# A change to a kernel

A Trainium2 kernel in Tile for eight cores. Each change is traced through the code before it is run; then its result is given, and at the end why.

## The inputs

From the reference program:

~~~python
kernel_name = 'mk_macaron_d1_jaxref_r4_939477'
_drawn_inputs = setup_float32
def setup_float32(seed: int=0):
    np.random.seed(seed)
    _w = jnp.asarray
    def _L0_attn_setup():
        import jax, jax.numpy as jnp
        import numpy as np
        B, N, D, H = (2, 512, 256, 8)
        DH = D // H
        key = jax.random.key(0)
        k0, k1, k2 = jax.random.split(key, 3)
        s = 1.0 / np.sqrt(D).astype(np.float32)
        return {'x': jax.random.normal(k0, (B, N, D), dtype=jnp.float32), 'w_qkv': jax.random.normal(k1, (3 * D, D), dtype=jnp.float32) * s, 'b_qkv': jnp.zeros((3 * D,), dtype=jnp.float32), 'w_o': jax.random.normal(k2, (D, D), dtype=jnp.float32) * s, 'b_o': jnp.zeros((D,), dtype=jnp.float32)}
    _L0_attn_in = _L0_attn_setup()
    def _L0_ffn_setup():
        import jax, jax.numpy as jnp
        import numpy as np
        from functools import partial
        HEADS = 16
        EPS = 1e-12
        def _l2_normalize(z):
            n = jnp.linalg.norm(z, axis=-1, keepdims=True)
            return z / jnp.maximum(n, EPS)
        key = jax.random.key(0)
        kx, kq, kk, kv, ko, kf = jax.random.split(key, 6)
        B, S, D, L = (2, 512, 256, 256)
        scale = 0.02
        return {'x': jax.random.normal(kx, (B, S, D), dtype=jnp.float32), 'Wq': jax.random.normal(kq, (D, L), dtype=jnp.float32) * scale, 'Wk': jax.random.normal(kk, (D, L), dtype=jnp.float32) * scale, 'Wv': jax.random.normal(kv, (D, L), dtype=jnp.float32) * scale, 'Wo': jax.random.normal(ko, (L, D), dtype=jnp.float32) * scale, 'Wff': jax.random.normal(kf, (D, D), dtype=jnp.float32) * scale}
    _L0_ffn_in = _L0_ffn_setup()
    _d = {'L0_attn_x': _L0_attn_in['x'], 'L0_attn_w_qkv': _L0_attn_in['w_qkv'], 'L0_attn_b_qkv': _L0_attn_in['b_qkv'], 'L0_attn_w_o': _L0_attn_in['w_o'], 'L0_attn_b_o': _L0_attn_in['b_o'], 'L0_ffn_Wq': _L0_ffn_in['Wq'], 'L0_ffn_Wk': _L0_ffn_in['Wk'], 'L0_ffn_Wv': _L0_ffn_in['Wv'], 'L0_ffn_Wo': _L0_ffn_in['Wo'], 'L0_ffn_Wff': _L0_ffn_in['Wff']}
    _x0 = _d['L0_attn_x']
    _d['L0_attn_x'] = jax.random.normal(jax.random.fold_in(jax.random.key(0), 1), (8, 1024, 256), dtype=_x0.dtype)
    del _x0
    return _d
def setup_float32(seed=0):
    import zlib
    import numpy as np
    out = dict(_drawn_inputs(seed))
    spreads = {'L0_attn_b_qkv': (0.0, 0.1), 'L0_attn_b_o': (0.0, 0.8)}
    factors = {'L0_ffn_Wq': 8.0, 'L0_ffn_Wk': 8.0}
    for name, (base, spread) in spreads.items():
        noise = np.random.default_rng([zlib.crc32(name.encode()), seed]).standard_normal(out[name].shape)
        drawn = base * np.exp(spread * noise) if base else spread * noise
        out[name] = jnp.asarray(drawn.astype(out[name].dtype))
    for name, factor in factors.items():
        out[name] = (out[name] * factor).astype(out[name].dtype)
    return out
def setup_inputs():
    return {k: jnp.asarray(v).astype(jnp.bfloat16) for k, v in setup_float32(0).items()}
~~~

## The kernel

This version passes the check below.

~~~python
from contextlib import ExitStack, contextmanager
import concourse.bass as bass
from concourse import mybir
from concourse.libnrt import PhysicalAddress
from concourse.replica_groups import get_dma_mask_from_physical, logical_to_physical_core_id
from concourse.masks import make_identity
BF = mybir.dt.bfloat16
F32 = mybir.dt.float32
I32 = mybir.dt.int32
AF = mybir.ActivationFunctionType
ALU = mybir.AluOpType
AX = mybir.AxisListType
ET = mybir.EngineType
NT = 8
D = 256
H = 16
DH = 16
LN_EPS = 1e-5
L2_EPS2 = 1e-24
S60 = float(2**60)
S26 = float(2**26)
SAFE = (60.0 * 16.0) ** 2
LAG = 11
class Plan:
    def __init__(self, banks):
        self.ops, self.writers, self.users, self.banks, self.rings = [], {}, {}, banks, {}
        self.at = {}
    def op(self, engs, fn, reads=(), writes=(), alloc=None):
        o = dict(engs=engs, fn=fn, deps=[], alloc=alloc, n=len(self.ops), at=max([self.at.get(k, 0.0) for k in reads], default=0.0))
        for k in reads:
            o["deps"] += [w for w in self.writers.get(k, []) if w not in o["deps"]]
        for k in writes:
            self.writers.setdefault(k, []).append(o["n"])
        for k in (*reads, *writes):
            self.users.setdefault(k, []).append(o["n"])
        if alloc:
            self.rings.setdefault(alloc[1], []).append(alloc[0])
        self.ops.append(o)
    def issue(self, free=None):
        ops, n = self.ops, len(self.ops)
        tailc = [0.0] * n
        for o in reversed(ops):
            tailc[o["n"]] += min(o["engs"].values())
            for d in o["deps"]:
                tailc[d] = max(tailc[d], tailc[o["n"]] + 0.15)
        t = {e: 0.0 for e in "PAVG"}
        t.update(free or {})
        end, where, ring, todo, out = {}, {}, {}, set(range(n)), []
        while todo:
            best = {}
            for i in sorted(todo):
                o = ops[i]
                if any(d not in end for d in o["deps"]):
                    continue
                ready0 = o["at"]
                if o["alloc"]:
                    r = ring.get(o["alloc"][1], [])
                    m = len(r) - self.banks[o["alloc"][1]]
                    if o["alloc"][0] != self.rings[o["alloc"][1]][len(r)]:
                        continue
                    if m >= 0:
                        us = self.users[r[m]]
                        if any(u not in end for u in us):
                            continue
                        ready0 = max(ready0, max(end[u] for u in us) + 0.15)
                cand = None
                for e, c in o["engs"].items():
                    st = max(t[e], ready0)
                    for d in o["deps"]:
                        same = where[d] == e
                        lat = (0.0 if e == "P" else 0.13) if same else (0.2 if where[d] == "P" else 0.17)
                        st = max(st, end[d] + lat)
                    if cand is None or st + c < cand[0] + cand[2]:
                        cand = (st, e, c)
                best.setdefault(cand[1], []).append((cand[0], -tailc[i], i, cand[2]))
            pick = None
            for e, cs in best.items():
                lo = min(c[0] for c in cs)
                c = min((c for c in cs if c[0] <= lo + 0.1), key=lambda c: (c[1], c[0]))
                if pick is None or c[0] < pick[0]:
                    pick = (c[0], e, c[2], c[3])
            st, e, i, c = pick
            todo.remove(i)
            end[i], where[i] = st + c, e
            t[e] = st + c
            if ops[i]["alloc"]:
                ring.setdefault(ops[i]["alloc"][1], []).append(ops[i]["alloc"][0])
            out.append((st, len(out), i, e))
        for st, _, i, e in sorted(out):
            ops[i]["fn"](e)
def input_shard_spec():
    return {"L0_attn_x": (("core_a", "core_b", "hbm"), None, None)}
def kernel(tc, ins, outs):
    nc = tc.nc
    x_in = ins["L0_attn_x"]
    out = outs[0]
    with (
        tc.sbuf_pool(name="const", bufs=1) as cp,
        tc.sbuf_pool(name="big", bufs=1) as bp,
        tc.sbuf_pool(name="work", bufs=3) as wp,
        tc.sbuf_pool(name="pp", bufs=14) as ppool,
    ):
        pools = {}
        x0 = bp.tile([128, NT, D], BF, name="x0")
        xv = x_in.rearrange("o (p t) d -> (o p) t d", t=NT)
        nc.sync.dma_start(out=x0[:, 0:2, :], in_=xv[:, 0:2, :])
        nc.scalar.dma_start(out=x0[:, 2:4, :], in_=xv[:, 2:4, :])
        nc.sync.dma_start(out=x0[:, 4:6, :], in_=xv[:, 4:6, :])
        nc.scalar.dma_start(out=x0[:, 6:8, :], in_=xv[:, 6:8, :])
        def load_w(name, eng):
            t = cp.tile([128, 2, D], BF, name=name)
            eng.dma_start(out=t[:], in_=ins[name].rearrange("(c p) l -> p c l", p=128))
            return t
        wk = load_w("L0_ffn_Wk", nc.gpsimd)
        wq = load_w("L0_ffn_Wq", nc.gpsimd)
        wv = load_w("L0_ffn_Wv", nc.sync)
        wo = load_w("L0_ffn_Wo", nc.sync)
        wff = load_w("L0_ffn_Wff", nc.sync)
        wqkv = cp.tile([128, 6, D], BF, name="wqkv")
        nc.sync.dma_start(out=wqkv[:], in_=ins["L0_attn_w_qkv"].rearrange("(c p) l -> p c l", p=128))
        w_o = load_w("L0_attn_w_o", nc.sync)
        brow = cp.tile([128, 768], BF, name="brow")
        borow = cp.tile([128, 2, D], BF, name="borow")
        neghalf = cp.tile([128, NT], F32, name="neghalf")
        nc.gpsimd.memset(neghalf[:], -0.5)
        ident = cp.tile([128, 128], BF, name="ident")
        make_identity(nc, ident[:])
        nc.vector.memset(brow[:].bitcast(I32), 0)
        nc.vector.memset(borow[:].rearrange("p a b -> p (a b)").bitcast(I32), 0)
        nc.sync.dma_start(out=brow[0:1, :], in_=ins["L0_attn_b_qkv"][0:768].unsqueeze(0))
        for i in range(2):
            nc.sync.dma_start(out=borow[0:1, i, :], in_=ins["L0_attn_b_o"][0:256].unsqueeze(0))
        msk16 = cp.tile([128, 8], F32, name="msk16")
        msk32 = cp.tile([128, 4], F32, name="msk32")
        def head_masks(e):
            nc.vector.tensor_reduce(msk16[:], ident[:].rearrange("p (h e) -> p h e", e=16), AX.X, ALU.add)
            nc.vector.tensor_reduce(msk32[:], ident[:].rearrange("p (h e) -> p h e", e=32), AX.X, ALU.add)
        tiny = cp.tile([128, 1], F32, name="tiny")
        nc.vector.memset(tiny[:], 0.0)
        tout = cp.tile([128, 1], F32, name="tout")
        gsel = cp.tile([128, 2, H], BF, name="gsel")
        ones16 = cp.tile([16, 1], F32, name="ones16")
        erow = cp.tile([128, 128], BF, name="erow")
        mask = cp.tile([128, 2, 4, 32], BF, name="mask")
        xa = bp.tile([128, NT, 264], BF, name="xa")
        urow = cp.tile([128, D], BF, name="urow")
        def late_consts():
            nc.gpsimd.memset(gsel[:], 0.0)
            for g in range(2):
                nc.gpsimd.tensor_copy(gsel[:, g, 8 * g : 8 * g + 8], msk16[:])
            nc.gpsimd.memset(ones16[:], 1.0)
            nc.gpsimd.memset(erow[:], 0.0)
            nc.gpsimd.memset(erow[0:1, :], 1.0)
            for c in range(2):
                nc.gpsimd.tensor_copy(mask[:, c], msk32[:].unsqueeze(2).to_broadcast([128, 4, 32]))
            nc.gpsimd.memset(xa[:, :, D : D + 1], 1.0)
            nc.gpsimd.memset(urow[:], 0.0)
        def S_tile():
            return pools["S"].tile([128, 2, 512], F32, name="S")
        def M_tile(dt=F32, n=512):
            return pools["M"].tile([128, n], dt, name="M")
        @contextmanager
        def bank_pools(**banks):
            with ExitStack() as stack:
                for tag, n in banks.items():
                    pools[tag] = stack.enter_context(tc.psum_pool(name=f"banks_{tag}", bufs=n))
                yield Phase(banks)
        def bank(tag, dt=F32):
            return pools[tag].tile([128, 512], dt, name=tag)
        @contextmanager
        def attention_pools():
            with tc.psum_pool(name="sps", bufs=3) as a, tc.psum_pool(name="aps", bufs=1) as b, tc.psum_pool(name="mps", bufs=1) as c:
                pools.update(S=a, A=b, M=c)
                yield
        def cpy(eng, dst, src):
            if eng is nc.scalar:
                nc.scalar.activation(dst, src, AF.Copy)
            else:
                eng.tensor_copy(dst, src)
        def table(func):
            nc.scalar.activation(tout[:], tiny[:], func)
        table(AF.Exp)
        wT = cp.tile([128, 2, 3, D], BF, name="wT")
        woT = cp.tile([128, 2, D], BF, name="woT")
        wcat = cp.tile([128, 2, 512], BF, name="wcat")
        woTT = cp.tile([128, 2, D], BF, name="woTT")
        bP = cp.tile([128, 3, D], BF, name="bP")
        nbk = cp.tile([128, D], BF, name="nbk")
        bkB = cp.tile([128, D], F32, name="bkB")
        bqf = cp.tile([128, 2], F32, name="bqf")
        def prep_wt(dc):
            ps = M_tile(BF, 1024)
            for ic in range(6):
                nc.tensor.transpose(ps[:, ic * 128 : (ic + 1) * 128], wqkv[:, ic, dc * 128 : (dc + 1) * 128], ident[:])
            for s in range(3):
                nc.vector.tensor_copy(
                    wT[:, dc, s, :].rearrange("p (h e) -> p h e", e=32), ps[:, s * 256 : s * 256 + 256].rearrange("p (e h) -> p h e", h=8)
                )
        def prep_wo():
            ps = M_tile(BF, 1024)
            for jc in range(2):
                for oc in range(2):
                    nc.tensor.transpose(ps[:, (jc * 2 + oc) * 128 : (jc * 2 + oc + 1) * 128], w_o[:, oc, jc * 128 : (jc + 1) * 128], ident[:])
            for mc in range(2):
                for lc in range(2):
                    i = 4 + mc * 2 + lc
                    nc.tensor.transpose(ps[:, i * 128 : (i + 1) * 128], wo[:, lc, mc * 128 : (mc + 1) * 128], ident[:])
            nc.vector.tensor_copy(woT[:].rearrange("p c n -> p (c n)"), ps[:, 0:512])
            nc.vector.tensor_copy(woTT[:].rearrange("p c n -> p (c n)"), ps[:, 512:1024])
        def prep_wcat():
            ps = M_tile()
            for lc in range(2):
                for mc in range(2):
                    nc.tensor.matmul(ps[:, lc * 256 : lc * 256 + 256], woTT[:, mc, lc * 128 : (lc + 1) * 128], wff[:, mc, :], start=mc == 0, stop=mc == 1)
            nc.vector.tensor_scalar(wcat[:, :, 0:D], ps[:].rearrange("p (c n) -> p c n", c=2), S26, None, ALU.mult)
            nc.gpsimd.tensor_copy(wcat[:, :, D:512], wo[:])
        def prep_bias():
            for s in range(3):
                nc.gpsimd.tensor_copy(bP[:, s, :].rearrange("p (h e) -> p h e", e=32), brow[:, s * 256 : s * 256 + 256].rearrange("p (e h) -> p h e", h=8))
            nc.gpsimd.tensor_scalar(nbk[:], bP[:, 1, :], 1024.0, None, ALU.mult)
        def prep_bias2():
            ps = M_tile()
            nc.tensor.matmul(ps[:, 0:256], erow[:], bP[:, 1, :], start=True, stop=True)
            for c in range(2):
                nc.tensor.matmul(ps[:, 256 + c : 257 + c], bP[:, 0, c * 128 : c * 128 + 128], erow[:, 0:1], start=True, stop=True)
            nc.vector.tensor_copy(bkB[:], ps[:, 0:256])
            nc.vector.tensor_copy(bqf[:], ps[:, 256:258])
        def rsqrt(dst, src, n):
            nc.gpsimd.tensor_tensor(dst, src, neghalf[:, 0:n], ALU.pow)
        xnT = bp.tile([128, 2, 1024], BF, name="xnT")
        qP = bp.tile([128, 2, 1024], BF, name="qP")
        kP = bp.tile([128, 2, 1024], BF, name="kP")
        kTz = bp.tile([128, H, 1024], BF, name="kTz")
        v = bp.tile([128, NT, H, DH], BF, name="v")
        z = bp.tile([128, NT, H, DH], BF, name="z")
        zT = bp.tile([128, 2, 1024], BF, name="zT")
        sq = bp.tile([128, 2, 2, 1024], BF, name="sq")
        def hsl(half):
            return slice(half * 512, half * 512 + 512)
        def proj(ps, w, g, half):
            for dc in range(2):
                nc.tensor.matmul(ps, w[:, dc, g * 128 : (g + 1) * 128], xnT[:, dc, hsl(half)], start=dc == 0, stop=dc == 1)
        def k_mask(h, eng, cols=slice(0, 1024)):
            if eng is nc.gpsimd:
                nc.gpsimd.tensor_scalar(kTz[:, h, cols], kP[:, h // 8, cols], msk16[:, h % 8 : h % 8 + 1], 0.0, ALU.mult, ALU.add)
            else:
                nc.vector.tensor_scalar(kTz[:, h, cols], kP[:, h // 8, cols], msk16[:, h % 8 : h % 8 + 1], None, ALU.mult)
        def v_blocks(t0):
            ps = M_tile()
            for i in range(2):
                for dc in range(2):
                    nc.tensor.matmul(ps[:, i * 256 : (i + 1) * 256], xnT[:, dc, (t0 + i) * 128 : (t0 + i + 1) * 128], wv[:, dc, :], start=dc == 0, stop=dc == 1)
            nc.vector.tensor_copy(v[:, t0 : t0 + 2].rearrange("p t h d -> p t (h d)"), ps[:].rearrange("p (t n) -> p t n", t=2))
        def proj1(w, dst, half, g=1):
            ps = M_tile()
            proj(ps[:], w, g, half)
            nc.vector.tensor_copy(dst[:, g, hsl(half)], ps[:])
        def proj0(w, dst, half):
            proj1(w, dst, half, 0)
        def attention(flag, hooks):
            mx = wp.tile([16, 2, 2], F32, name="mx")
            def squares(g):
                for j, src in enumerate((qP, kP)):
                    nc.gpsimd.tensor_tensor(sq[:, j, g, :], src[:, g, :], src[:, g, :], ALU.mult)
            def head_max(j, half):
                ps = M_tile()
                for g in range(2):
                    nc.tensor.matmul(ps[0:16, :], gsel[:, g, :], sq[:, j, g, hsl(half)], start=g == 0, stop=g == 1)
                nc.vector.tensor_reduce(mx[:, j, half : half + 1], ps[0:16, :], AX.X, ALU.max)
            def flag_set():
                mm = wp.tile([16, 2], F32, name="mm")
                nc.vector.tensor_tensor(mm[:], mx[:, :, 0], mx[:, :, 1], ALU.max)
                ok = wp.tile([16, 1], F32, name="ok")
                nc.vector.tensor_tensor(ok[:], mm[:, 0:1], mm[:, 1:2], ALU.mult)
                nc.vector.tensor_scalar(ok[:], ok[:], SAFE, None, ALU.is_le)
                return ok
            def flag_out():
                ps = M_tile()
                nc.tensor.matmul(ps[0:1, 0:1], oks[0][:], ones16[:], start=True, stop=True)
                nc.vector.tensor_copy(flag[:], ps[0:1, 0:1])
            def zT_early():
                ps = M_tile(BF, 1024)
                zf = z[:].rearrange("p t h d -> p t (h d)")
                for t in range(NT):
                    nc.tensor.transpose(ps[:, t * 128 : (t + 1) * 128], zf[:, t, 0:128], ident[:])
                nc.vector.tensor_copy(zT[:, 0, :], ps[:])
            oks = []
            todo = {
                0: [lambda: v_blocks(0)],
                1: [lambda: proj0(wk, kP, 1)],
                3: [lambda: v_blocks(2)],
                5: [lambda: k_mask(0, nc.vector, hsl(1)), lambda: [k_mask(h, nc.gpsimd, hsl(1)) for h in range(1, 4)]],
                7: [lambda: v_blocks(4)],
                9: [lambda: [k_mask(h, nc.gpsimd) for h in range(4, 8)]],
                11: [lambda: v_blocks(6)],
                18: [lambda: proj1(wk, kP, 0)],
                23: [lambda: proj1(wk, kP, 1)],
                28: [lambda: proj1(wq, qP, 0)],
                33: [lambda: proj1(wq, qP, 1), lambda: [k_mask(h, nc.gpsimd) for h in range(8, 16)]],
                36: [lambda: squares(0)],
                40: [lambda: squares(1)],
                72: [lambda: head_max(0, 0)],
                76: [lambda: head_max(0, 1)],
                80: [lambda: head_max(1, 0)],
                84: [lambda: head_max(1, 1)],
                88: [lambda: oks.append(flag_set())],
                96: [flag_out],
                100: [zT_early],
            }
            for k_, f in hooks.items():
                todo.setdefault(k_, []).append(f)
            tiles = [(g, kb, h) for g in range(4) for kb in range(8) for h in range(4)]
            acc, Ps, vss, dens = {}, {}, {}, {}
            def av(j):
                g, kb, h = tiles[j]
                if kb == 0 and h == 0:
                    acc[0] = pools["A"].tile([128, NT, 4, DH], F32, name="acc")
                a = acc[0]
                P, vs = Ps.pop(j), vss[j // 4]
                for qb in range(NT):
                    nc.tensor.matmul(
                        a[:, qb, h, :], P[:, qb * 128 : (qb + 1) * 128], vs[:, h, :], start=kb == 0 and h == 0 and qb == 0, stop=kb == 7, skip_group_check=True
                    )
                if kb == 7 and h == 3:
                    cpy(nc.scalar if g == 3 else nc.vector, z[:, :, 4 * g : 4 * g + 4, :], a[:])
            n = len(tiles)
            done = 0
            def sums(i):
                g, kb, h = tiles[i]
                last = i >= n - 4
                (den, rd), vs = dens[i // 4], vss[i // 4]
                P = Ps[i]
                if i < n - 3:
                    junk = wp.tile([128, 512], BF, name="junk")
                    nc.vector.tensor_tensor_reduce(junk[:], P[:, 0:512], P[:, 512:1024], 1.0, 0.0, ALU.add, ALU.add, den[:, h : h + 1])
                hs = slice(h, h + 1) if last else slice(0, 4)
                if last or h == 3:
                    nc.vector.reciprocal(rd[:, hs, 0], den[:, hs])
                    hn = hs.stop - hs.start
                    nc.vector.tensor_tensor(
                        vs[:, hs, :], v[:, kb, 4 * g + hs.start : 4 * g + hs.stop, :], rd[:, hs, :].to_broadcast([128, hn, DH]), ALU.mult
                    )
            for i in range(n):
                g, kb, h = tiles[i]
                hd = 4 * g + h
                S = S_tile()
                for half in range(2):
                    nc.tensor.matmul(S[:, half, :], kTz[:, hd, kb * 128 : (kb + 1) * 128], qP[:, hd // 8, hsl(half)], start=True, stop=True)
                P = ppool.tile([128, 1024], BF, name="P")
                Ps[i] = P
                if h == 0:
                    dens[i // 4] = (wp.tile([128, 4], F32, name="den"), wp.tile([128, 4, 1], F32, name="rd"))
                    vss[i // 4] = wp.tile([128, 4, DH], BF, name="vs", bufs=5)
                nc.scalar.activation(
                    P[:], S[:].rearrange("p a b -> p (a b)"), AF.Exp, scale=1.0 / 16.0, accum_out=dens[i // 4][0][:, h : h + 1] if i >= n - 3 else None
                )
                lag = LAG if i < n - 24 else max(8, LAG - (i - (n - 24)) // 3)
                if i == n - 1:
                    lag = 4
                while done <= i - lag:
                    av(done)
                    done += 1
                for f in todo.get(i, []):
                    f()
                if i >= 3:
                    sums(i - 3)
            table(AF.Gelu)
            for i in range(n - 3, n):
                sums(i)
            fv = nc.values_load(flag[0:1, 0:1], min_val=0, max_val=16)
            with tc.If(fv != 16, preferred_fallthrough_block=False):
                redo([Ps[j] for j in range(done, n)], [vss[j] for j in range(done // 4, n // 4)], acc[0])
            for j in range(done, n):
                av(j)
        def redo(pending_P, pending_vs, acc3):
            with tc.For_i(0, 2) as g2:
                with tc.For_i(0, 8) as hh:
                    h = g2 * 8 + hh
                    acc = M_tile()[:, 0 : NT * DH].rearrange("p (t d) -> p t d", d=DH)
                    for kb in range(8):
                        S = S_tile()
                        for half in range(2):
                            nc.tensor.matmul(
                                S[:, half, :],
                                kTz[:].rearrange("p h n -> p (h n)")[:, bass.ds(h * 1024 + kb * 128, 128)],
                                qP[:].rearrange("p g n -> p (g n)")[:, bass.ds(g2 * 1024 + half * 512, 512)],
                                start=True,
                                stop=True,
                            )
                        Sf = S[:].rearrange("p a b -> p (a b)")
                        nm = wp.tile([128, 1], F32, name="nm")
                        nc.vector.tensor_reduce(nm[:], Sf, AX.X, ALU.max, negate=True)
                        nc.vector.tensor_scalar(nm[:], nm[:], 1.0 / 16.0, None, ALU.mult)
                        P = sq[:, kb % 2, (kb // 2) % 2, :]
                        den = wp.tile([128, 1], F32, name="dn")
                        nc.scalar.activation(P, Sf, AF.Exp, bias=nm[:], scale=1.0 / 16.0, accum_out=den[:])
                        rd = wp.tile([128, 1], F32, name="rd1")
                        nc.vector.reciprocal(rd[:], den[:])
                        vs = wp.tile([128, DH], BF, name="vs1")
                        nc.vector.tensor_scalar(vs[:], v[:].rearrange("p t h d -> p (t h d)")[:, bass.ds(h * DH + kb * D, DH)], rd[:], None, ALU.mult)
                        for qb in range(NT):
                            nc.tensor.matmul(
                                acc[:, qb, :], P[:, qb * 128 : (qb + 1) * 128], vs[:], start=kb == 0 and qb == 0, stop=kb == 7, skip_group_check=True
                            )
                    zc = wp.tile([128, NT, DH], BF, name="zc")
                    nc.vector.tensor_copy(zc[:], acc)
                    zv = z[:].rearrange("p t h d -> p t (h d)")
                    nc.vector.tensor_copy(zv[:, :, bass.ds(h * DH, DH)], zc[:])
            zf = z[:].rearrange("p t h d -> p t (h d)")
            ps = M_tile(BF, 1024)
            for t in range(NT):
                nc.tensor.transpose(ps[:, t * 128 : (t + 1) * 128], zf[:, t, 0:128], ident[:])
            nc.vector.tensor_copy(zT[:, 0, :], ps[:])
            for P in pending_P:
                nc.vector.memset(P[:].bitcast(I32), 0)
            for vs in pending_vs:
                nc.vector.memset(vs[:], 0.0)
            nc.vector.tensor_copy(acc3[:], z[:, :, 12:16, :])
            table(AF.Gelu)
        E = dict(A=nc.scalar, V=nc.vector, G=nc.gpsimd)
        junk_as = [cp.tile([128, D], BF, name=f"junk_a{i}") for i in range(2)]
        uniq = [0, 0]
        def junk_a():
            uniq[1] += 1
            return junk_as[uniq[1] % 2][:]
        def T(shape, dt=F32):
            uniq[0] += 1
            return bp.tile(shape, dt, name=f"w{uniq[0]}")
        class Phase(Plan):
            def __init__(self, banks):
                super().__init__(banks)
                self.b = {}
            def take(self, key, tag, dt=F32):
                if key not in self.b:
                    self.b[key] = bank(tag, dt)
                return self.b[key]
            def pe(self, cost, fn, key, tag, reads, dt=F32, first=True):
                def go(e):
                    fn(self.take(key, tag, dt))
                self.op({"P": cost}, go, reads, [key], (key, tag) if first else None)
            def ln_stats(self, xt, j, name, style, sums=None):
                src = [f"{name}{2 * j}", f"{name}{2 * j + 1}"]
                nm, rs, ve = T([128, 2]), T([128, 2]), T([128, 2])
                if style == "V":
                    mv, sts = T([128, 2, 2]), [T([128, 6]), T([128, 6])]
                    for i in range(2):
                        self.op({"V": 0.335}, lambda e, i=i: nc.vector.bn_stats(sts[i][:], xt[:, 2 * j + i, :]), [src[i]], [f"{name}st{2 * j + i}"])
                        self.op({"V": 0.075}, lambda e, i=i: nc.vector.bn_aggr(mv[:, i, :], sts[i][:]), [f"{name}st{2 * j + i}"], [f"{name}mv{j}"])
                    self.op({"V": 0.07}, lambda e: nc.vector.tensor_scalar(ve[:], mv[:, :, 1], LN_EPS, None, ALU.add), [f"{name}mv{j}"], [f"{name}ve{j}"])
                    self.op({"V": 0.07}, lambda e: nc.vector.tensor_scalar(nm[:], mv[:, :, 0], -1.0, None, ALU.mult), [f"{name}mv{j}"], [f"{name}nm{j}"])
                else:
                    ss = T([128, 2])
                    if sums is None:
                        sums = T([128, NT])
                        for i in range(2):
                            self.op(
                                {"A": 0.36},
                                lambda e, i=i: nc.scalar.activation(junk_a(), xt[:, 2 * j + i, :], AF.Copy, accum_out=sums[:, 2 * j + i : 2 * j + i + 1]),
                                [src[i]],
                                [f"{name}su{j}"],
                            )
                    self.op(
                        {"V": 0.07},
                        lambda e: nc.vector.tensor_scalar(nm[:], sums[:, 2 * j : 2 * j + 2], -1.0 / 256, None, ALU.mult),
                        [*src, f"{name}su{j}"],
                        [f"{name}nm{j}"],
                    )
                    for i in range(2):
                        self.op(
                            {"A": 0.493},
                            lambda e, i=i: nc.scalar.activation(
                                junk_a(), xt[:, 2 * j + i, :], AF.Square, bias=nm[:, i : i + 1], accum_out=ss[:, i : i + 1]
                            ),
                            [src[i], f"{name}nm{j}"],
                            [f"{name}ss{j}"],
                        )
                    self.op(
                        {"V": 0.07}, lambda e: nc.vector.tensor_scalar(ve[:], ss[:], 1.0 / 256, LN_EPS, ALU.mult, ALU.add), [f"{name}ss{j}"], [f"{name}ve{j}"]
                    )
                self.op({"G": 0.664}, lambda e: rsqrt(rs[:], ve[:], 2), [f"{name}ve{j}", f"{name}rs{j - 1}"], [f"{name}rs{j}"])
                return nm, rs
            def ln_scale(self, xt, j, name, st, dst, out, costs):
                nm, rs = st
                nb = T([128, 2])
                for i in range(2):
                    t = 2 * j + i
                    def go(e, i=i, t=t):
                        if e == "V":
                            nc.vector.tensor_scalar(dst(t), xt[:, t, :], nm[:, i : i + 1], rs[:, i : i + 1], ALU.add, ALU.mult)
                        elif e == "G":
                            nc.gpsimd.tensor_tensor(nb[:, i : i + 1], nm[:, i : i + 1], rs[:, i : i + 1], ALU.mult)
                            nc.gpsimd.tensor_scalar(dst(t), xt[:, t, :], rs[:, i : i + 1], nb[:, i : i + 1], ALU.mult, ALU.add)
                        else:
                            nc.gpsimd.tensor_tensor(nb[:, i : i + 1], nm[:, i : i + 1], rs[:, i : i + 1], ALU.mult)
                            nc.scalar.activation(dst(t), xt[:, t, :], AF.Identity, bias=nb[:, i : i + 1], scale=rs[:, i : i + 1])
                    self.op(costs, go, [f"{name}{t}", f"{name}nm{j}", f"{name}rs{j}"], [f"{out}{t}"])
            def transposes(self, key, src, out, t):
                for dc in range(2):
                    k = f"{key}{t // 4}{dc}"
                    def go(ps, dc=dc):
                        o = (t % 4) * 128
                        nc.tensor.transpose(ps[:, o : o + 128], src(t)[:, dc * 128 : (dc + 1) * 128], ident[:])
                    self.pe(0.11, go, k, "T", [f"{out}{t}"], BF, first=k not in self.users)
            def T_evac(self, key, dst, out, half):
                for dc in range(2):
                    k = f"{key}{half}{dc}"
                    self.op({"V": 0.331, "A": 0.478}, lambda e, dc=dc, k=k: cpy(E[e], dst[:, dc, hsl(half)], self.b[k][:]), [k], [f"{out}{half}"])
            def enter(self):
                for t in range(NT):
                    self.transposes("tpn", xn_of, "xn", t)
                    if t % 4 == 3:
                        half = t // 4
                        self.T_evac("tpn", xnT, "xnT", half)
                        for w, dst, nm in ((wk, kP, "k"), (wq, qP, "q")):
                            if nm == "k" and half:
                                continue
                            key = f"p{nm}{half}"
                            self.pe(0.86, lambda ps, w=w, half=half: proj(ps[:], w, 0, half), key, "B", [f"xnT{half}"])
                            self.op(
                                {"A": 0.48, "V": 0.6},
                                lambda e, key=key, dst=dst, half=half: cpy(E[e], dst[:, 0, hsl(half)], self.b[key][:]),
                                [key],
                                [f"{nm}P{half}"],
                            )
                for h in range(4):
                    self.op({"V": 0.263}, lambda e, h=h: k_mask(h, E[e], hsl(0)), ["kP0", "msk"], [f"km{h}"])
            def ffn(self, xt, xo, name, sums=None):
                zf = z[:].rearrange("p t h d -> p t (h d)")
                self.at["z"] = 0.8
                for half in range(2):
                    def tz(ps, half=half):
                        for i in range(4):
                            nc.tensor.transpose(ps[:, i * 128 : (i + 1) * 128], zf[:, 4 * half + i, 128:256], ident[:])
                    self.pe(0.43, tz, f"tz{half}", "T", ["z"], BF)
                    self.op(
                        {"A": 0.478, "V": 0.331},
                        lambda e, half=half: cpy(E[e], zT[:, 1, hsl(half)], self.b[f"tz{half}"][:]),
                        [f"tz{half}"],
                        [f"zT{half}"],
                    )
                for j in range(4):
                    kz, ky = f"z{name}{j}", f"y{name}{j}"
                    def mm(ps, c, o, j=j):
                        for i in range(2):
                            t = 2 * j + i
                            nc.tensor.matmul(
                                ps[:, i * 256 : (i + 1) * 256],
                                zT[:, c, t * 128 : (t + 1) * 128],
                                wcat[:, c, o : o + D],
                                start=c == 0 and i == 0,
                                stop=c == 1,
                                skip_group_check=True,
                            )
                    for key, tag, o in ((ky, "B", 0), (kz, "C", D)):
                        self.pe(0.43, lambda ps, mm=mm, o=o: mm(ps, 0, o), key, tag, [])
                        self.op({"P": 0.43}, lambda e, mm=mm, o=o, key=key: mm(self.b[key], 1, o), [key, f"zT{j // 2}"], [key + "+"])
                    mvy, ssz, sts = T([128, 2, 2]), T([128, 2]), [T([128, 6]), T([128, 6])]
                    t1, m2, r = T([128, 2]), T([128, 2]), T([128, 2])
                    p = f"{name}{j}."
                    for i in range(2):
                        c = slice(i * 256, (i + 1) * 256)
                        self.op(
                            {"A": 0.357},
                            lambda e, i=i, c=c, kz=kz, ssz=ssz: nc.scalar.activation(junk_a(), self.b[kz][:, c], AF.Square, accum_out=ssz[:, i : i + 1]),
                            [kz + "+"],
                            [p + "ssz"],
                        )
                        self.op({"V": 0.331}, lambda e, i=i, c=c, ky=ky, sts=sts: nc.vector.bn_stats(sts[i][:], self.b[ky][:, c]), [ky + "+"], [p + f"st{i}"])
                        self.op({"V": 0.075}, lambda e, i=i, sts=sts, mvy=mvy: nc.vector.bn_aggr(mvy[:, i, :], sts[i][:]), [p + f"st{i}"], [p + "mv"])
                    self.op(
                        {"V": 0.07},
                        lambda e, m2=m2, mvy=mvy: nc.vector.tensor_tensor(m2[:], mvy[:, :, 0], mvy[:, :, 0], ALU.mult),
                        [p + "mv"],
                        [p + "m2a"],
                    )
                    self.op(
                        {"V": 0.07},
                        lambda e, t1=t1, ssz=ssz: nc.vector.tensor_scalar(t1[:], ssz[:], L2_EPS2, S60 * L2_EPS2 / 256, ALU.max, ALU.mult),
                        [p + "ssz"],
                        [p + "t1"],
                    )
                    self.op(
                        {"V": 0.07},
                        lambda e, m2=m2, mvy=mvy: nc.vector.tensor_tensor(m2[:], m2[:], mvy[:, :, 1], ALU.add),
                        [p + "m2a"],
                        [p + "m2"],
                    )
                    self.op(
                        {"V": 0.07},
                        lambda e, m2=m2, t1=t1: nc.vector.scalar_tensor_tensor(t1[:], m2[:], 256.0, t1[:], ALU.mult, ALU.max),
                        [p + "m2", p + "t1"],
                        [p + "p"],
                    )
                    self.op({"G": 0.664}, lambda e, r=r, t1=t1: rsqrt(r[:], t1[:], 2), [p + "p", f"{name}{j - 1}.r"], [p + "r"])
                    for i in range(2):
                        t = 2 * j + i
                        gl = T([128, D], BF)
                        c = slice(i * 256, (i + 1) * 256)
                        self.op(
                            {"A": 0.358},
                            lambda e, i=i, c=c, ky=ky, gl=gl, r=r: nc.scalar.activation(gl[:], self.b[ky][:, c], AF.Gelu, scale=r[:, i : i + 1]),
                            [ky + "+", p + "r"],
                            [f"gl{t}"],
                        )
                        self.op(
                            {"V": 0.335},
                            lambda e, t=t, gl=gl: nc.vector.scalar_tensor_tensor(
                                xo[:, t, :], gl[:], 0.5, xt[:, t, :], ALU.mult, ALU.add, accum_out=None if sums is None else sums[:, t : t + 1]
                            ),
                            [f"gl{t}"],
                            [f"{name}{t}"],
                        )
        order = tc.manual_schedule(engines={ET.PE, ET.Activation, ET.DVE, ET.Pool})
        order.__enter__()
        def xn_of(t):
            return xa[:, t, 0:D]
        with bank_pools(B=3, T=4) as ph:
            for t in range(NT):
                ph.at[f"x{t}"] = 0.35 * (t // 2)
            ph.op({"V": 0.4}, head_masks, [], ["msk"])
            for j in range(4):
                st = ph.ln_stats(x0, j, "x", "A" if j == 3 else "V")
                ph.ln_scale(x0, j, "x", st, xn_of, "xn", {"V": 0.256, "G": 0.8})
            ph.enter()
            ph.issue()
        with attention_pools():
            flag = wp.tile([1, 1], I32, name="flag", bufs=2)
            attention(
                flag,
                {
                    28: late_consts,
                    40: lambda: prep_wt(0),
                    46: lambda: prep_wt(1),
                    52: prep_wo,
                    58: prep_wcat,
                    62: prep_bias,
                    90: prep_bias2,
                },
            )
        x1 = bp.tile([128, NT, D], F32, name="x1")
        x2 = bp.tile([128, NT, D], F32, name="x2")
        s1 = bp.tile([128, NT], F32, name="s1")
        s2 = bp.tile([128, NT], F32, name="s2")
        xaT = bp.tile([128, 2, 1024], BF, name="xaT")
        qlT = bp.tile([128, 2, 1024], BF, name="qlT")
        Cs = cp.tile([128, 2, 257], BF, name="Cs")
        sc = cp.tile([128, 2], F32, name="sc")
        T1s = cp.tile([128, 2, D], BF, name="T1s")
        VKm = cp.tile([128, 256], BF, name="VKm")
        A = cp.tile([128, 2, D], BF, name="A")
        with bank_pools(B=4, C=2, T=2) as ph:
            ph.ffn(x0, x1, "x1_", s1)
            for j in range(4):
                st = ph.ln_stats(x1, j, "x1_", "V" if j == 3 else "A", s1)
                ph.ln_scale(x1, j, "x1_", st, xn_of, "xa", {"V": 0.33, "G": 0.8})
            count = [0, 0]
            for t in range(NT):
                for c in range(2):
                    def gram(ps, t=t, c=c):
                        nc.tensor.matmul(ps[:, 0:257], xa[:, t, c * 128 : (c + 1) * 128], xa[:, t, 0:257], start=count[c] == 0, stop=count[c] == 7)
                        count[c] += 1
                    ph.pe(0.215, gram, f"C{c}", "C", [f"xa{t}"], first=t == 0)
                ph.transposes("tpa", xn_of, "xa", t)
            def project_q(half):
                for ic in range(2):
                    def qmm(ps, half=half, ic=ic):
                        for dc in range(2):
                            nc.tensor.matmul(ps[:], wT[:, dc, 0, ic * 128 : (ic + 1) * 128], xaT[:, dc, hsl(half)], start=dc == 0, stop=dc == 1)
                    def qev(e, half=half, ic=ic):
                        ps, dst = ph.b[f"Q{half}{ic}"], qlT[:, ic, hsl(half)]
                        if e == "A":
                            nc.scalar.activation(dst, ps[:], AF.Identity, bias=bqf[:, ic : ic + 1])
                        else:
                            nc.vector.tensor_scalar(dst, ps[:], bqf[:, ic : ic + 1], None, ALU.add)
                    ph.pe(0.86, qmm, f"Q{half}{ic}", "B", [f"xaT{half}"])
                    ph.op({"A": 0.571, "V": 0.658}, qev, [f"Q{half}{ic}"], [f"qlT{half}"])
            for half in range(2):
                ph.T_evac("tpa", xaT, "xaT", half)
            project_q(0)
            for c in range(2):
                ph.op({"V": 0.4} if c == 0 else {"A": 0.32}, lambda e, c=c: (cpy(E[e], Cs[:, c, :], ph.b[f"C{c}"][:, 0:257]), cpy(E[e], sc[:, c : c + 1], ph.b[f"C{c}"][:, 256:257])), [f"C{c}"], ["Cs"])
            def t1mm(ps):
                for c in range(2):
                    for dc in range(2):
                        nc.tensor.matmul(ps[:, c * 256 : c * 256 + 256], Cs[:, dc, c * 128 : (c + 1) * 128], wT[:, dc, 1, :], start=dc == 0, stop=dc == 1)
            ph.pe(0.6, t1mm, "T1", "B", ["Cs"])
            for c in range(2):
                ph.op(
                    {"V": 0.396},
                    lambda e, c=c: nc.vector.scalar_tensor_tensor(
                        T1s[:, c, :], bkB[:], sc[:, c : c + 1], ph.b["T1"][:, c * 256 : c * 256 + 256], ALU.mult, ALU.add
                    ),
                    ["T1"],
                    ["T1s"],
                )
            def umm(ps):
                for dc in range(2):
                    nc.tensor.matmul(ps[0:1, 0:256], Cs[:, dc, 256:257], wT[:, dc, 1, :], start=dc == 0, stop=False)
                nc.tensor.matmul(ps[0:1, 0:256], erow[:, 0:1], nbk[:], start=False, stop=True)
            ph.pe(0.65, umm, "U", "B", ["Cs"])
            ph.op({"A": 0.27}, lambda e: cpy(E[e], urow[0:1, :], ph.b["U"][0:1, 0:256]), ["U"], ["urow"])
            project_q(1)
            def vkmm(ps):
                for c in range(2):
                    cs = slice(c * 128, c * 128 + 128)
                    for dc in range(2):
                        nc.tensor.matmul(ps[:, cs], wT[:, dc, 2, cs], T1s[:, dc, cs], start=dc == 0, stop=False)
                    nc.tensor.matmul(ps[:, cs], bP[:, 2, cs], urow[:, cs], start=False, stop=True)
            ph.pe(0.66, vkmm, "VK", "B", ["T1s", "urow"])
            ph.op(
                {"V": 0.335}, lambda e: nc.vector.tensor_tensor(VKm[:], ph.b["VK"][:, 0:256], mask[:].rearrange("p c a b -> p (c a b)"), ALU.mult), ["VK"], ["VKm"]
            )
            for c in range(2):
                ph.pe(
                    0.22,
                    lambda ps, c=c: nc.tensor.matmul(ps[:, 0:256], VKm[:, c * 128 : (c + 1) * 128], woT[:, c, :], start=True, stop=True),
                    f"A{c}",
                    "B",
                    ["VKm"],
                )
                ph.op({"V": 0.331, "A": 0.265}, lambda e, c=c: cpy(E[e], A[:, c, :], ph.b[f"A{c}"][:, 0:256]), [f"A{c}"], ["A"])
            for k in range(4):
                def delta(ps, k=k):
                    nc.tensor.matmul(ps[:], erow[:], borow[:].rearrange("p a b -> p (a b)"), start=True, stop=False, skip_group_check=True)
                    for i in range(2):
                        t = 2 * k + i
                        for ic in range(2):
                            nc.tensor.matmul(
                                ps[:, i * 256 : (i + 1) * 256], qlT[:, ic, t * 128 : (t + 1) * 128], A[:, ic, :], start=False, stop=ic == 1, skip_group_check=True
                            )
                ph.pe(1.2, delta, f"D{k}", "C", ["A", f"qlT{k // 2}"])
                for i in range(2):
                    t = 2 * k + i
                    ph.op(
                        {"V": 0.335},
                        lambda e, k=k, i=i, t=t: nc.vector.scalar_tensor_tensor(
                            x2[:, t, :], ph.b[f"D{k}"][:, i * 256 : (i + 1) * 256], 1.0, x1[:, t, :], ALU.mult, ALU.add, accum_out=s2[:, t : t + 1]
                        ),
                        [f"D{k}", f"x1_{t}"],
                        [f"x2_{t}"],
                    )
            for j in range(4):
                st = ph.ln_stats(x2, j, "x2_", "V" if j == 3 else "A", s2)
                ph.ln_scale(x2, j, "x2_", st, xn_of, "xn", {"V": 0.33, "G": 0.8})
            ph.op({"A": 1.4}, lambda e: table(AF.Exp), ["x1_ss2", "gl7"], ["exp"])
            ph.enter()
            ph.issue()
        with attention_pools():
            flag2 = wp.tile([1, 1], I32, name="flag", bufs=2)
            attention(flag2, {})
        every = bp.tile([128, 4, 8, 2 * D], BF, name="every")
        outv = out.rearrange("r (p u f) d -> p u r (f d)", u=4, f=2)
        class Own:
            def __getitem__(self, ix):
                _, t, _ = ix
                return every[:, t // 2, 0, (t % 2) * D : (t % 2 + 1) * D]
        with bank_pools(B=4, C=2, T=2) as ph, tc.collective(replica_groups=[list(range(8))], shared_outs=[every[:]], sems=4) as cc:
            sems = cc.sems
            def send(j):
                for arm in tc.SwitchCoreId([ET.Pool, ET.SP], n=128):
                    rank = arm.logical % 8
                    root = arm.logical - rank
                    def phys(r):
                        return logical_to_physical_core_id(root + r, arm.node_id_4, trn_type="TRN2")
                    if rank:
                        pa = PhysicalAddress.from_phys(phys(0), node_id=arm.node_id_4)
                        cc.remote_dma(
                            every[:, j, rank, :],
                            every[:, j, 0, :],
                            remote_sem=sems[j],
                            pid=pa.pnc,
                            routing_id=pa.rid,
                            dma_engine_mask=get_dma_mask_from_physical(arm.pa.phys, phys(0)),
                        )
                    else:
                        if j == 0:
                            cc.wait_entry_barrier(synchronizes=[every[:]])
                        inc = sum(bin(get_dma_mask_from_physical(phys(r), phys(0))).count("1") for r in range(1, 8))
                        cc.wait_inc(sems[j], inc, acquire=[every[:, j, 1:8]])
                        own = 0 if j >= 2 else 1
                        nc.sync.dma_start(out=outv[:, j, own:8], in_=every[:, j, own:8])
            ph.ffn(x2, Own(), "x3_")
            ph.issue()
            for j in range(2):
                nc.sync.dma_start(out=outv[:, j, 0], in_=every[:, j, 0])
            for j in range(4):
                send(j)
        order.__exit__(None, None, None)
~~~

## The check

Each version is built for the chip and then run in the instruction-level simulator with its race detector on. The run must end, and the outputs must be finite and agree with the reference within bounds. A version can fail by a data race, a semaphore race, a deadlock, NaN or inf, wrong values, a read of memory that it has not written, or a refusal by the build. The simulator fills memory that was never written with NaN and refuses most reads of bytes that still belong to an earlier tile. Tile gives a tile its slot at its first write; tiles of one tag take their slots in the order in which the code first writes them, while other ready work may be reordered; a deadlock over slots is found when the kernel is built. The race detector takes semaphore waits and drains, with what follows from them, as order. Queue order serves between TensorE's matmuls and transposes, except in the row-tile case below; on another engine it does not order a compute instruction's write after an earlier compute instruction's read, whatever the distance. It also counts as data races, when nothing orders them, two engines on one PSUM bank and 32-partition quadrant, reads included; two matmuls from different row tiles of one tiling mode into one bank and quadrant; and two Pool instructions in which different Q7 cores both read or both write the same 16 partitions, the cores being counted from each operand's start partition. A wait on an engine's compute instruction covers its earlier compute instructions. Most reads of SBUF or PSUM bytes last written under another tensor's name are refused, padding included.

## Change 1, to the kernel above

~~~diff
--- before.py
+++ after.py
@@ -125,6 +125,8 @@
         nc.gpsimd.memset(neghalf[:], -0.5)
         ident = cp.tile([128, 128], BF, name="ident")
         make_identity(nc, ident[:])
+        warm = cp.tile([128, 512], BF, name="warm")
+        nc.vector.memset(warm[:].bitcast(I32), 0)
         nc.vector.memset(brow[:].bitcast(I32), 0)
         nc.vector.memset(borow[:].rearrange("p a b -> p (a b)").bitcast(I32), 0)
         nc.sync.dma_start(out=brow[0:1, :], in_=ins["L0_attn_b_qkv"][0:768].unsqueeze(0))
@@ -286,10 +288,9 @@
                 nc.vector.tensor_copy(zT[:, 0, :], ps[:])
             oks = []
             todo = {
-                0: [lambda: v_blocks(0)],
                 1: [lambda: proj0(wk, kP, 1)],
-                3: [lambda: v_blocks(2)],
-                5: [lambda: k_mask(0, nc.vector, hsl(1)), lambda: [k_mask(h, nc.gpsimd, hsl(1)) for h in range(1, 4)]],
+                3: [lambda: v_blocks(0)],
+                5: [lambda: v_blocks(2), lambda: [k_mask(h, nc.gpsimd, hsl(1)) for h in range(4)]],
                 7: [lambda: v_blocks(4)],
                 9: [lambda: [k_mask(h, nc.gpsimd) for h in range(4, 8)]],
                 11: [lambda: v_blocks(6)],
@@ -438,6 +439,9 @@
                 def go(e):
                     fn(self.take(key, tag, dt))
                 self.op({"P": cost}, go, reads, [key], (key, tag) if first else None)
+            def warm_up(self, tag, n, reads):
+                first = "W" not in self.b and "W" not in self.users
+                self.pe(0.22, lambda ps: nc.tensor.matmul(ps[:, 0:n], warm[:, 0:128], warm[:, 0:n], start=True, stop=True), "W", tag, reads, first=first)
             def ln_stats(self, xt, j, name, style, sums=None):
                 src = [f"{name}{2 * j}", f"{name}{2 * j + 1}"]
                 nm, rs, ve = T([128, 2]), T([128, 2]), T([128, 2])
@@ -614,15 +618,19 @@
         order.__enter__()
         def xn_of(t):
             return xa[:, t, 0:D]
-        with bank_pools(B=3, T=4) as ph:
+        with bank_pools(B=3, T=4, W=1) as ph:
+            for _ in range(11):
+                ph.warm_up("W", 512, [])
             for t in range(NT):
                 ph.at[f"x{t}"] = 0.35 * (t // 2)
             ph.op({"V": 0.4}, head_masks, [], ["msk"])
             for j in range(4):
                 st = ph.ln_stats(x0, j, "x", "A" if j == 3 else "V")
                 ph.ln_scale(x0, j, "x", st, xn_of, "xn", {"V": 0.256, "G": 0.8})
+            for t in range(NT):
+                ph.warm_up("W", 256, [f"xn{t}"])
             ph.enter()
-            ph.issue()
+            ph.issue(dict(P=-2.0))
         with attention_pools():
             flag = wp.tile([1, 1], I32, name="flag", bufs=2)
             attention(
@@ -739,9 +747,13 @@
                         [f"D{k}", f"x1_{t}"],
                         [f"x2_{t}"],
                     )
+            for t in range(NT):
+                ph.warm_up("B", 512, [f"x2_{t}"])
             for j in range(4):
                 st = ph.ln_stats(x2, j, "x2_", "V" if j == 3 else "A", s2)
                 ph.ln_scale(x2, j, "x2_", st, xn_of, "xn", {"V": 0.33, "G": 0.8})
+            for t in range(NT):
+                ph.warm_up("B", 512, [f"xn{t}"])
             ph.op({"A": 1.4}, lambda e: table(AF.Exp), ["x1_ss2", "gl7"], ["exp"])
             ph.enter()
             ph.issue()
@@ -780,9 +792,12 @@
                         own = 0 if j >= 2 else 1
                         nc.sync.dma_start(out=outv[:, j, own:8], in_=every[:, j, own:8])
             ph.ffn(x2, Own(), "x3_")
+            def send_first(e):
+                for j in range(2):
+                    nc.sync.dma_start(out=outv[:, j, 0], in_=every[:, j, 0])
+                send(0)
+            ph.op({"G": 1.2}, send_first, ["x3_0", "x3_1", "x3_1.r"], ["send0"])
             ph.issue()
-            for j in range(2):
-                nc.sync.dma_start(out=outv[:, j, 0], in_=every[:, j, 0])
-            for j in range(4):
+            for j in range(1, 4):
                 send(j)
         order.__exit__(None, None, None)
~~~

### Trace

1. The diff, hunk by hunk.
- Constants: a new SBUF tile `warm` [128,512] BF, zeroed by VectorE through an I32 view.
- `todo`: `v_blocks(0)` moves from 0 to 3, `v_blocks(2)` from 3 to 5, and `k_mask(0, ..., hsl(1))` moves from VectorE to GpSimd.
- `Phase.warm_up`: matmuls of `warm` into key "W", in a bank of the given tag.
- First phase: a new pool W=1, 11 + 8 warm-ups, and `issue(dict(P=-2.0))`.
- Second phase: 8 + 8 warm-ups in tag "B".
- Last phase: the two own-slice output DMAs and `send(0)` move into a planned op `send_first`, issued inside `ph.issue()`; `send(1..3)` stay after it.

2. `warm`. Writer: `nc.vector.memset(warm[:].bitcast(I32), 0)`, 1024 bytes per partition as 256 I32 words, all of them. Readers: `warm[:, 0:128]` stationary and `warm[:, 0:n]` moving, n = 256 or 512. K = 128, M = 128, and N ≤ 512 F32 fits one bank. Both operands are BF in SBUF, written under that name before `order.__enter__()`. This closes.

3. Does `v` still come before its readers? `sums(i - 3)` runs at the end of trip i, after the `todo` entries. The first read of `v` is `sums(3)` at i = 6 (h == 3, kb = 0); `v_blocks(0)` runs at i = 3. kb = 1 is read at i = 10, and kb = 2 at i = 14 against `v_blocks(2)` at i = 5. kb = 4 is read at i = 22 against 7, and kb = 6 at i = 30 against 11. The first `av` runs at i = 11. All writes come first.

4. `k_mask(0)` on GpSimd: it reads `kP[:, 0, 512:1024]`, written by `proj0(wk, kP, 1)` at i = 1, and `msk16`, both in SBUF. It writes `kTz[:, 0, 512:1024]`, first read at kb = 4, i = 16. Its neighbours on Pool are the masks of heads 1 to 3, which write other slices; each Q7 core serves its own 16 partitions. No conflict.

5. Banks in the first phase: B 3 + T 4 + W 1 = 8, exactly the eight banks. Only the first `warm_up` carries `alloc`; later ones see "W" in `self.users`. `take` creates the tile for whichever runs first, and tag W has a single ring entry. Repeated writes are TensorE to TensorE, full array, with start=True, so queue order serves. Nothing reads the bank.

6. `issue(dict(P=-2.0))`: `t["P"]` is -2, but `st = max(t[e], ready0)` and `ready0` is at least 0.0, so starts stay at 0 or later. Harmless to order.

7. Could the second phase run out of B slots? The order of B allocations is y0..y3 (0-3), Q00, Q01, T1, U (4-7), Q10, Q11, VK, A0 (8-11), A1 (12), W (13), then pk0, pq0, pq1 (14-16). W holds its bank until the warm-up on xn7. The last entry, 16, needs entry 12 finished, not 13. W, pk0, pq0 and pq1 make four live tiles in four slots. W itself needs Q11's evacuation, which does not depend on x2. No cycle.

8. Does the altered order of the second phase expose an undeclared hazard on `xa`? xn writes `xa[:, t, 0:D]`, which the grams and the tpa transposes read. xn{t} needs x2, which needs D, which needs A (hence Cs and all 16 grams) and qlT of that half (hence its transposes). The order is forced by declared dependencies.

9. `send_first`. It is `ph.op({"G": 1.2}, send_first, ["x3_0", "x3_1", "x3_1.r"], ["send0"])`. In `ffn` the outputs are keyed `f"{name}{t}"`, so "x3_0" and "x3_1" are t = 0 and 1. `Own` maps t to `every[:, t // 2, 0, ...]`, so both land in `every[:, 0, 0]`. "x3_1.r" is `p + "r"` with j = 1: the rsqrt result of pair 1, not an output. `send(0)` reads only `every[:, 0, 0, :]`, so it is covered.

10. The body also holds `for j in range(2): nc.sync.dma_start(out=outv[:, j, 0], in_=every[:, j, 0])`. Trip j = 1 reads `every[:, 1, 0]`, written by x3_2 (columns 0:256) and x3_3 (columns 256:512). Neither key is in the reads. Before the change the loop stood after `ph.issue()`, so all eight writes had been emitted. Tile derives dependencies from the order in which instructions are traced: a DMA traced ahead of its writer gets a write-after-read edge only, and reads what is there.

11. Does the planner emit `send_first` ahead of x3_2 or x3_3? Emission sorts by planned start. Let gelu1 end at time e on A.
- x3_1 starts at e + 0.17 and ends at e + 0.505. `send_first` may then start at e + 0.675 if Pool is free.
- gelu2 and gelu3 follow on A at 0.358 each, so gelu3 ends no earlier than e + 0.716 and x3_3 starts no earlier than e + 0.886.
- Thus the send precedes x3_3 by about 0.2, provided gelu0 and gelu1 go first and Pool is free.

gelu0/gelu1 have a tail of about 0.358 + 0.15 + 0.335 + 0.15 + 1.2 = 2.2, against about 0.84 for gelu2/gelu3, and their rsqrt ends earlier, so they do go first.

12. Is Pool free then? Its other ops are r0 to r3 at 0.664 each. A rough run gives r0 near 4.4-5.1, r1 near 5.3-6.0, r2 near 6.1-6.8 and r3 near 6.9-7.6. On A the squares of pairs 2 and 3 outrank gelu0; if they go first in this rough run, gelu1 ends near 7.15, x3_1 near 7.66 and the send starts near 7.83. x3_2 starts near 7.68 and x3_3 near 8.03. If gelu0 and gelu1 come sooner, r2 or r3 may still be pending, and an rsqrt that straddles the send's ready time by more than 0.2 would push it past x3_3. The estimate is hand-made, but the gap favours the send first.

13. What does the DMA then read? `every` is `bp.tile([128, 4, 8, 2 * D], BF, name="every")`, created for this phase, and slot [1, 0] has x3_2 and x3_3 as its only writers. With the send ahead of x3_3, columns 256:512 of `every[:, 1, 0]` have never been written, on every core. The DMA copies them to `outv[:, 1, 0]`, and no later store repairs it: `send(1)` uses own = 1 and stores 1:8 only.

14. The rest of the send: on the root, Pool or SP waits on sems[0] before r2/r3 if these are emitted later. The other ranks' slices do not depend on the root's later Pool work in the printed lines. The internals of `wait_entry_barrier` are left out. No cycle shows.

15. Weighing: the warm-ups, banks and moved `todo` entries close. The one fault is the missing dependency for the j = 1 store in `send_first`. It is met when the planner places the send ahead of x3_3, which the costs favour by about 0.2. The forecast is a read of never-written bytes of `every`, whose NaN fill would otherwise reach the output. A pass remains possible if Pool is busy just long enough.

Verdict before the run: it reads memory that it has not written, or goes out of bounds (chance of passing: 21 in 100).

### Result

The version read memory that it had not written, or went out of bounds.

~~~text
concourse.bass_interp.WorkerFailure: Worker process crashed during simulation: 1 (exit code 1), 2 (exit code 1), 3 (exit code 1), 4 (exit code 1), 5 (exit code 1), 6 (exit code 1), 7 (exit code 1), 8 (exit code 1)
Worker 1 raised RuntimeError: Attempt to read data for sbuf tensor every_5665 (id: 927) accessed memory that's uninitialized
(The other workers' errors are in this exception's `raised`, and on stderr.)
~~~

## Trying a fix

Steps 10 and 13 found it: the message's `every_5665`, raised by worker 1, is `every`, and the unwritten part is `every[:, 1, 0]`. `send_first` declares `x3_0` and `x3_1`, so only the j = 0 store belongs there; the j = 1 store must follow `ph.issue()`.

~~~diff
--- before.py
+++ after.py
@@ -794,9 +794,9 @@
             ph.ffn(x2, Own(), "x3_")
             def send_first(e):
-                for j in range(2):
-                    nc.sync.dma_start(out=outv[:, j, 0], in_=every[:, j, 0])
+                nc.sync.dma_start(out=outv[:, 0, 0], in_=every[:, 0, 0])
                 send(0)
             ph.op({"G": 1.2}, send_first, ["x3_0", "x3_1", "x3_1.r"], ["send0"])
             ph.issue()
+            nc.sync.dma_start(out=outv[:, 1, 0], in_=every[:, 1, 0])
             for j in range(1, 4):
                 send(j)
~~~

The j = 0 store and `send(0)` read only what `x3_0` and `x3_1` cover. The j = 1 store is traced after all eight writers, and every output block is still stored once. No tile, bank or plan cost changes. The remaining risk is a fault hidden by the early stop: the entry barrier now precedes later writes of `every`, or a race in the warm-ups. A pass is likelier than not. Chance of passing: 77 in 100.

The patched version passed the check.

The pass confirms that the j = 1 store was the refused read, and it cures the fault; the patched version was not run on a chip. It gives up issuing that store inside the plan, while the j = 0 store and `send(0)` stay early. The forecast's "read only what `x3_0` and `x3_1` cover" is false on the root: there `send(0)` stores `every[:, 0, 1:8]`, which `acquire=` covers. Its "must follow `ph.issue()`" is too strict: a planned op that declares `x3_2` and `x3_3` would also be emitted after both writers.

## Why change 1 failed

The rule comes from the kernel's planner: `Plan.issue` places an op by its declared reads and emits in sorted order of planned start, so a slice that the body reads without a declared key may be read before its writer is emitted. In the passing kernel the loop stood after `ph.issue()`, when all eight outputs had been emitted.

A chip would be harmed (not run): Tile does not make the DMA wait for a write that is traced after it, so stale SBUF bytes can reach `outv[:, 1, 0]`, and no later store rewrites that slice: `send(1)` stores from own = 1.

The trace in hindsight. Steps 9 to 11 decided it: the declared keys cover pair 0 and the rsqrt of pair 1, while the moved loop also reads the outputs of pair 1. The result settles step 12's doubt about Pool being busy, as the early read did occur; its times and those of step 11 were hand estimates. Step 9's "reads only `every[:, 0, 0, :]`" is false on the root, where `send(0)` stores `every[:, 0, 1:8]` instead; the count in `acquire=` covers that store, so the verdict does not change. Step 14 left out the unprinted `wait_entry_barrier`; its claim that Pool or SP waits on sems[0] before r2/r3 is false for Pool, since `cc.wait_inc` by default executes nothing and holds no engine: here the store that SP issues waits, as a later access of the acquired buffers. Step 13's "on every core" fits the crash of all eight workers, though only worker 1's message is printed. The W bank count in steps 5 and 7 recounts correctly, and the patched version's pass shows no fault that the early stop had hidden.

To carry over. When code that ran after a planner's issue call becomes a planned op, compare every buffer slice its body reads, on every loop trip, with the keys it declares; an undeclared trip can be emitted before its writer.
